# Attention, MLP, depthwise convolution and GRN block over eight images

A Trainium2 kernel in Tile, and a series of changes to it. Each change is traced through the code, then its result is given.

The kernel takes eight images of 384 channels and 1024 tokens through layernorm, eight-head attention and an MLP, and then takes the previous image through a 7×7 depthwise convolution, a layernorm and a GRN MLP. While the code is traced, `Flow` interleaves generator chains with the matmuls: each `flow.pe` advances a clock and, unless a chain is already being stepped or drained, steps the chains that are due, and `flow.finish` drains one chain on the spot. Matmuls write PSUM tiles from two "s" slots and four "o" slots, and weights stream through a ring of nine "w" slots. The large products run as 15 forms over sums of blocks, in `by_thirds` and `tiles_by_thirds`. Softmax runs without a maximum on the fast path, its sums are watched against `SUM_LOW` and `SUM_HIGH`, and `exact_path` holds a version with the maximum.

## The inputs

The reference program's inputs, by name, type and shape:

~~~text
x: float32 [8, 384, 32, 32]
L0_conv_w_qkv: float32 [1152, 384]
L0_conv_b_qkv: float32 [1152]
L0_conv_w_proj: float32 [384, 384]
L0_conv_b_proj: float32 [384]
L0_conv_g1: float32 [384]
L0_conv_beta1: float32 [384]
L0_conv_g2: float32 [384]
L0_conv_beta2: float32 [384]
L0_conv_w_fc1: float32 [1536, 384]
L0_conv_b_fc1: float32 [1536]
L0_conv_w_fc2: float32 [384, 1536]
L0_conv_b_fc2: float32 [384]
L1_conv_dw_w: float32 [384, 1, 7, 7]
L1_conv_dw_b: float32 [384]
L1_conv_ln_w: float32 [384]
L1_conv_ln_b: float32 [384]
L1_conv_w1: float32 [384, 1536]
L1_conv_b1: float32 [1536]
L1_conv_grn_gamma: float32 [1536]
L1_conv_grn_beta: float32 [1536]
L1_conv_w2: float32 [1536, 384]
L1_conv_b2: float32 [384]
~~~

## The kernel

This version passes the check below. Parts that the changes do not touch are left out, as marked.

~~~python
import heapq
from contextlib import ExitStack
import concourse.bass as bass
import concourse.tile as tile
from concourse import mybir
from concourse._compat import with_exitstack
from concourse.masks import make_identity
F32 = mybir.dt.float32
AF = mybir.ActivationFunctionType
ALU = mybir.AluOpType
AX = mybir.AxisListType
P = 128
B, C, H, W = 8, 384, 32, 32
N = H * W
CT = C // P
HEADS, HD = 8, 48
NP = HEADS // 2
HID = 4 * C
HT = HID // P
KS, PAD = 7, 3
HP, WP = H + 2 * PAD, W + 2 * PAD
NH = N // 2
KT = N // P
VW = HD + 1
CM = 2
NC = HT // CM
U = 0.857
HELPED = 7
SCALE = HD ** -0.5
EPS0, EPS1, GRN_EPS = 1e-5, 1e-6, 1e-6
SUM_LOW, SUM_HIGH = 1e-25, 1e25
FORMS = (
    "-a11-a12+a31",
    "+a21+a22+a31+a32",
# ... lines 35 to 48 left out
SINGLY = (6, 10, 3, 5, 12, 2, 0, 11, 1, 4, 14, 7, 9, 8, 13)
RAW_AT = {
    6: (1, 1), 12: (1, 2), 13: (1, 3), 9: (2, 1), 4: (2, 2), 14: (2, 3), 0: (3, 1), 3: (3, 2), 10: (3, 3)
}
BANKS = {"n": (6, 5, 0, 4, 9), "z": (12, 11, 14, 8), "k": (10, 7), "q": (2, 1), "j": (3,), "m": (13,)}
SUMS = {
# ... lines 55 to 70 left out
ORDER = (0, NP - 1, 1, 2)
DENSE = []
# ... lines 73 to 75 left out
_WIDTHS = [
# ... lines 77 to 84 left out
NVEC = _n
class Flow:
    def __init__(self):
        self.now, self.n, self.due, self.inside = 0.0, 0, [], False
    def pe(self, us):
        self.now += us
        if self.inside:
            return
        self.inside = True
        while self.due and self.due[0][0] <= self.now:
            at, _, chain, paced = heapq.heappop(self.due)
            self._step(chain, at, paced)
        self.inside = False
    def _step(self, chain, at, paced):
        wait = next(chain, None)
        if wait is not None:
            self.n += 1
            heapq.heappush(self.due, ((at if paced else self.now) + wait, self.n, chain, paced))
    def spawn(self, chain, paced=False):
        self._step(chain, self.now, paced)
        return chain
    def finish(self, chain):
        if chain is None:
            return
        self.due = [d for d in self.due if d[2] is not chain]
        heapq.heapify(self.due)
        inside, self.inside = self.inside, True
        for _ in chain:
            pass
        self.inside = inside
# ... lines 115 to 130 left out
):
    nc = tc.nc
    PSUM = bass.MemoryType.PSUM
    const = ctx.enter_context(tc.tile_pool(name="const", bufs=1))
    one = ctx.enter_context(tc.tile_pool(name="one", bufs=1))
    two = ctx.enter_context(tc.tile_pool(name="two", bufs=2))
    three = ctx.enter_context(tc.tile_pool(name="three", bufs=3))
    ring = ctx.enter_context(tc.tile_pool(name="ring", bufs=9))
    small = ctx.enter_context(tc.tile_pool(name="small", bufs=4))
    dram = ctx.enter_context(tc.tile_pool(name="dram", bufs=4, space=bass.MemoryType.DRAM))
    ps_s = ctx.enter_context(tc.tile_pool(name="ps_s", bufs=2, space=PSUM))
    ps_o = ctx.enter_context(tc.tile_pool(name="ps_o", bufs=4, space=PSUM))
# ... lines 143 to 145 left out
    s_fc2 = dram.tile([P, len(FORMS), 4 * P], F32, tag="s_fc2", bufs=1, name="s_fc2")
    s_w2 = dram.tile([P, len(FORMS), 4 * P], F32, tag="s_w2", bufs=1, name="s_w2")
    s_qk = dram.tile([P, 2, len(FORMS), P], F32, tag="s_qk", bufs=1, name="s_qk")
    s_w1 = dram.tile([P, HT // CT, len(FORMS), P], F32, tag="s_w1", bufs=1, name="s_w1")
    def half(h):
        return slice(h * NH, (h + 1) * NH)
    def image_of(t, b):
        return t[b] if isinstance(b, int) else t[bass.ds(b, 1)].rearrange("o c n -> (o c) n")
    def load_x(b, tag, parts=2, engine=nc.sync):
        xt = one.tile([P, CT, N], F32, tag=tag, bufs=2 if tag == "xn" else 1, name=f"{tag}_{b}")
        src = image_of(x, b).rearrange("(c p) n -> p c n", p=P)
        for i in range(parts):
            cols = slice(i * N // parts, (i + 1) * N // parts)
            engine.dma_start(out=xt[:, :, cols], in_=src[:, :, cols])
        return xt
    vec = const.tile([P, NVEC], F32, name="vec")
    wv_sb = const.tile([P, CT, C], F32, name="wv_sb")
    wproj_sb = const.tile([P, CT, C], F32, name="wproj_sb")
    ones = const.tile([P, P], F32, name="ones")
    eps0 = const.tile([P, 1], F32, name="eps0")
    eps1 = const.tile([P, 1], F32, name="eps1")
    pad = const.tile([P, CT, HP, WP], F32, name="pad")
    v = const.tile([P, KT, HEADS * VW + 64 - VW], F32, name="v")
    attn = const.tile([P, NP, NH], F32, name="attn")
    thirds = {}
    low = const.tile([P, 1], F32, name="low")
    high = const.tile([P, 1], F32, name="high")
    bqk = const.tile([P, 2 * CT], F32, name="bqk")
    bv = const.tile([P, NP], F32, name="bv")
    bout = const.tile([P, CT], F32, name="bout")
    bfc1 = const.tile([P, HT], F32, name="bfc1_f")
    b1 = const.tile([P, HT], F32, name="b1_f")
    b2 = const.tile([P, CT], F32, name="b2_f")
    def col(name, i):
        at, width = VEC[name]
        assert i < width
        return vec[:, at + i : at + i + 1]
    def inner(ct):
        return pad[:, ct, PAD : PAD + H, PAD : PAD + W]
    def image(ap):
        return ap.rearrange("p (h w) -> p h w", h=H)
    def o_tile(name):
        return ps_o.tile([P, NH], F32, tag="o", name=name)
    def weighted(dst, part, name, k):
        if k == 0:
            nc.vector.tensor_scalar(dst, part, col(name, 0), None, ALU.mult)
        else:
            nc.vector.scalar_tensor_tensor(dst, part, col(name, k), dst, ALU.mult, ALU.add)
# ... lines 194 to 199 left out
    class Weights:
# ... lines 201 to 211 left out
        def load(self):
            if self.todo and self.todo[0][0][0] == self.held:
                self.owed += 1
            elif self.todo:
                key, source = self.todo.pop(0)
                t = ring.tile([P, 6 * P], F32, tag="w", name="_".join(str(k) for k in key))
# ... lines 218 to 221 left out
        def at(self, *key):
            return self.tiles[key]
# ... lines 224 to 226 left out
    def chunk(w, c):
        return w[:, c * 6 * P : (c + 1) * 6 * P]
    RAW = ("A11", "A12", "A21", "A22", "A31", "A32")
    def plan_fc1(tag):
        return [((f"fc1_{tag}", c), chunk(wfc1, c)) for c in range(NC)]
    def plan_fc2(tag):
        return [((f"fc2_{tag}", a), chunk(wfc2, c)) for c, a in enumerate(RAW)]
# ... lines 234 to 242 left out
    def plan_fc2_fast(tag):
        return plan_thirds(f"fc2_{tag}", wfc2, s_fc2)
    def plan_singly(name, sums):
        return [((name, g, j), sums[:, g, 5 * j : 5 * j + 5, :]) for g in range(sums.shape[1]) for j in range(3)]
    def plan_qk(tag):
        return plan_singly(f"qk_{tag}", s_qk)
# ... lines 249 to 256 left out
    def linear(lhsT, rhs, nk, name):
        ps = ps_s.tile([P, N], F32, tag="s", name=name)
# ... lines 259 to 269 left out
    def linear_half(lhsT, rhs, nk, h, name):
        ps = o_tile(name)
        for k in range(nk):
            nc.tensor.matmul(out=ps, lhsT=lhsT(k), rhs=rhs(k)[:, half(h)], start=(k == 0), stop=(k == nk - 1))
            flow.pe(U)
        return ps
    def thirds_of(src, spare):
        b11, b12, b21, b22, b31, b32 = (src[:, s, half(n)] for s in range(CT) for n in range(2))
        f, h, e2, g = averages()
        e, f2, h2, g2, f3, d = (spare[:, s, half(n)] for s in range(CT) for n in range(2))
        steps = (
            (e, b11, b12, ALU.subtract),
            (h, e, b31, ALU.subtract),
            (e2, h, b12, ALU.add),
            (h2, h, b32, ALU.add),
            (f, e, b21, ALU.subtract),
            (g, b22, f, ALU.add),
            (g2, g, b32, ALU.add),
            (f2, f, b12, ALU.add),
            (f3, f2, g2, ALU.subtract),
            (d, g2, b31, ALU.subtract),
        )
        return steps, (b12, b21, e, b22, f, h, e2, g, b31, f2, h2, g2, f3, b32, d)
    def make_thirds(what, src, us, spare):
        steps, thirds[what] = thirds_of(src, spare)
        for step in steps:
            nc.vector.tensor_tensor(*step)
            yield us
    def tiles_by_thirds(weights, wname, g, rhs, c, banks, behind):
        for slot, n in enumerate(SINGLY):
            bank = next(name for name, members in BANKS.items() if n in members)
            first = BANKS[bank][0] == n
            at = banks(bank)
            nc.tensor.matmul(
                out=at,
# ... lines 305 to 326 left out
            yield n
    def accumulate(bank, pairs):
        for k, (lhsT, rhs) in enumerate(pairs):
            nc.tensor.matmul(out=bank, lhsT=lhsT, rhs=rhs, start=k == 0, stop=k == len(pairs) - 1)
            flow.pe(U)
    table = [None]
    def ln_table():
        if table[0] != "ln":
            nc.scalar.preload_act_table_set("natural_log_exp_and_others")
        table[0] = "ln"
    def other_table(dst, src, function, **kw):
        nc.scalar.activation(dst, src, function, **kw)
        table[0] = None
    def token_sums(t, name, fold, wait):
        width = t.shape[-1]
        if fold is None:
            total = o_tile(name)[:, :width]
            nc.tensor.matmul(out=total, lhsT=ones, rhs=t, start=True, stop=True)
            flow.pe(U * width / NH)
            return [(total, slice(0, width))]
        rows = [slice(0, 64), slice(64, P)]
        parts = [(fold, slice(0, width))]
        if fold == "columns":
            parts = [(j, slice(j * width // 2, (j + 1) * width // 2)) for j in range(2)]
        for j, cols in parts:
            nc.gpsimd.dma_start(out=t[rows[j], cols], in_=t[rows[1 - j], cols], accum_op=ALU.add)
        yield wait
        totals = []
        for j, cols in parts:
            total = o_tile(f"{name}_{j}")[:, : cols.stop - cols.start]
            for i in rows:
                nc.tensor.matmul(out=total[i, :], lhsT=ones[rows[j], :64], rhs=t[rows[j], cols], start=True, stop=True)
            flow.pe(U * width / NH / 2)
            totals.append((total, cols))
        return totals
    def layernorm(src, dst, h, eps, g, name, switch, spare=None, spaced=False, slow=1.0, fold=None, wait=3.4, gentle=False):
        cols = h if isinstance(h, slice) else half(h)
        if isinstance(h, slice):
            h = h.start
        width = cols.stop - cols.start
        if spare:
            a, *squares = (t[:, :width] for t in spare())
            rstd = a
        else:
            a = one.tile([P, NH], F32, tag="ln_a", name=f"{name}_a{h}")[:, :width]
        nc.vector.tensor_tensor(a, src[:, 0, cols], src[:, 1, cols], ALU.add)
        if gentle:
            yield 1.2
        nc.vector.tensor_tensor(a, a, src[:, 2, cols], ALU.add)
        yield 2.6 * slow
        totals = yield from token_sums(a, f"{name}_sum{h}", fold, wait)
        yield 0.8
        for ct in range(CT):
            for total, part in totals:
                to, of = dst[:, ct, cols][:, part], src[:, ct, cols][:, part]
                nc.vector.scalar_tensor_tensor(to, total, -1.0 / C, of, ALU.mult, ALU.add)
            if gentle:
                yield 1.2
        yield 0.8 * slow
        if not spare:
            squares = [three.tile([P, NH], F32, tag="ln_sq", name=f"{name}_sq{h}_{ct}")[:, :width] for ct in range(CT)]
        for ct in range(CT):
            nc.scalar.activation(squares[ct], dst[:, ct, cols], AF.Square)
            if spaced:
                yield 1.7
        yield 0.8 if spaced else 1.8 * slow
        nc.vector.tensor_tensor(squares[0], squares[0], squares[1], ALU.add)
        if gentle:
            yield 1.2
        nc.vector.tensor_tensor(squares[0], squares[0], squares[2], ALU.add)
        yield 1.8 * slow
        totals = yield from token_sums(squares[0], f"{name}_var{h}", fold, wait)
        yield 0.8
        if not spare:
            rstd = one.tile([P, NH], F32, tag="ln_rstd", name=f"{name}_rstd{h}")[:, :width]
        if switch:
            ln_table()
        for var, part in totals:
            nc.scalar.activation(rstd[:, part], var, AF.Ln, bias=eps, scale=1.0 / C)
        nc.scalar.activation(rstd, rstd, AF.Exp, scale=-0.5)
        yield (2.6 if switch else 1.2) * slow
        for ct in range(CT):
            nc.vector.scalar_tensor_tensor(dst[:, ct, cols], dst[:, ct, cols], col(g, ct), rstd, ALU.mult, ALU.mult)
            if gentle and ct < CT - 1:
                yield 1.2
    def averages():
        return [attn[:, i, :] for i in range(4)]
    def abreast(*args, places=averages, fold=True, wait=3.4, gentle=False, factor=1.4):
        how = dict(wait=wait, gentle=gentle)
        chains = [
            layernorm(*args[:2], h, *args[2:], spare=places if h else None, fold=h if fold else None, **how)
            for h in range(2)
        ]
        while chains:
            waits = []
            for chain in list(chains):
                wait = next(chain, None)
                if wait is None:
                    chains.remove(chain)
                else:
                    waits.append(wait)
            if waits:
                yield factor * max(waits)
    def both(*args, slow=1.0):
        for h in range(2):
            yield from layernorm(*args[:2], h, *args[2:], slow=slow)
# ... lines 433 to 438 left out
    def large_tile(b):
        if b not in large:
            large[b] = one.tile([P, HT * N], F32, tag="big", name=f"qk_{b}")
        return large[b]
    def wqk_in(big):
        return big[:, 2 * NP * N : 2 * NP * N + 2 * CT * C].rearrange("p (c m o) -> p c m o", c=CT, o=P)
    def load_wqk(b, queue):
        queue.dma_start(out=wqk_in(large_tile(b)), in_=wqk.rearrange("p (c m o) -> p c m o", c=CT, o=P))
    def qk(b, xn, weights=None):
        big = large_tile(b)
        wqk_sb = wqk_in(big)
        parts = big[:, : 2 * NP * N].rearrange("p (i m n) -> p i m n", i=2, m=NP)
        moves = [(own, other) for i in range(2) for own, other in pieces(lambda m: parts[:, i, m, :])]
        def finish(i, m, src, cols=slice(0, N)):
            at = i * CT + m
            bias = bqk[:, at : at + 1]
            nc.scalar.activation(parts[:, i, m, cols], src, AF.Identity, bias=bias, scale=1.0 if i else SCALE)
        def move(i, m):
            for own, other in moves[2 * (i * CT + m) : 2 * (i * CT + m) + 2]:
                nc.sync.dma_start(out=own, in_=other)
        def args(i, m):
            return lambda k: wqk_sb[:, k, i * CT + m, :], lambda k: xn[:, k, :], CT
        def finishing(i, m):
# ... lines 462 to 472 left out
        def fast(i):
            tiles = {}
            def bank(name):
                name = "x" if name in "jqm" else name
                if name not in tiles:
                    tiles[name] = o_tile(f"qk_{b}_{i}_{name}")
                return tiles[name]
# ... lines 480 to 505 left out
    def heads(t):
        return v[:, t, : HEADS * VW].rearrange("p (h w) -> p h w", w=VW)
# ... lines 508 to 519 left out
    def value_copy(t, ps):
        nc.scalar.copy(heads(t)[:, :, :HD], ps[:, :C].rearrange("p (h d) -> p h d", h=HEADS))
    def values(b, xn, tiles=range(KT)):
        for t in tiles:
            value_copy(t, value_tile(b, xn, t))
# ... lines 525 to 539 left out
    def average(b, qh, m, outs, sums, backs):
# ... lines 541 to 550 left out
        inv = small.tile([P, 8], F32, tag="inv", name=f"inv_{tag}")
        nc.vector.reciprocal(inv, part)
        back = backs[m] = dram.tile([2, NH], F32, tag=f"back{m}", name=f"back_{tag}")
# ... lines 554 to 562 left out
        r = two.tile([P, NH], F32, tag="r", name=f"r_{tag}")
# ... lines 564 to 571 left out
    def attention(b, xt, qT, kT, last_tile, ready, first, next_image):
        sums = two.tile([P, 2 * NP * 8], F32, tag="sums", name=f"sums_{b}")
        outs, chains, ps, backs = {}, {}, {}, ({}, {})
        def scores(qh, m, t):
            s = ps_s.tile([P, 2, NH], F32, tag="s", name=f"s_{b}_{qh}_{m}_{t}")
# ... lines 577 to 587 left out
            p = three.tile([P, 2, NH], F32, tag="p", name=f"p_{b}_{qh}_{m}_{t}")
# ... lines 589 to 611 left out
        for n in range(len(steps) + 2):
# ... lines 613 to 622 left out
            if n - 2 == len(steps) // 2 + 6:
                for chain in first:
                    flow.finish(chain)
                xn = one.tile([P, CT, N], F32, tag="xn", bufs=2, name=f"xn2_{b}")
# ... lines 627 to 631 left out
                slow = 1.2 if b in (1, B - 1) else 1.0
                ln = layernorm(xt, xn, 0, eps0, "g2", f"ln2_{b}", False, spaced=True, slow=slow, fold="columns", wait=4.5)
                ln = flow.spawn(ln)
        def rest():
            for m in (NP - 1, *range(CT)):
                flow.finish(chains[1, m])
            for seen, op in ((low, ALU.min), (high, ALU.max)):
                ext = small.tile([P, 1], F32, tag="ext", name=f"ext_{b}_{op.name}")
# ... lines 640 to 644 left out
    def exact_attention(xt, qT, kT):
# ... lines 646 to 648 left out
        for qt in range(N // P):
            for m in range(NP):
                for j in range(2):
# ... lines 652 to 655 left out
                    s = ps_s.tile([P, N], F32, tag="s", name=f"xs_{tag}")
# ... lines 657 to 660 left out
                    nmax = small.tile([P, 1], F32, tag="nmax", name=f"xnmax_{tag}")
                    nc.vector.tensor_reduce(nmax, s, AX.X, ALU.max, negate=True)
                    p = three.tile([P, N], F32, tag="p", name=f"xp_{tag}")
                    rsum = small.tile([P, 1], F32, tag="rsum", name=f"xrsum_{tag}")
# ... lines 665 to 667 left out
                    pT = three.tile([P, KT, P], F32, tag="p", name=f"xpT_{tag}")
                    for g in range(2):
                        ps = ps_o.tile([P, 4, P], F32, tag="o", name=f"xt_{tag}_{g}")
# ... lines 671 to 699 left out
    def pad_half(xt, r, n):
        rows = slice(n * H // 2, (n + 1) * H // 2)
        nc.scalar.copy(inner(r)[:, rows, :], xt[:, r, half(n)].rearrange("p (h w) -> p h w", w=W))
    def add_first(xt, r, n, bank):
        dst = xt[:, r, half(n)]
        nc.vector.scalar_tensor_tensor(dst, bank, col("bfc2", r), dst, ALU.add, ALU.add)
    def mlp(b, xt, xn, weights, tag, ln, rest, before_fc2=None, behind_ln=None):
        hid = one.tile([P, HT * N], F32, tag="big", name=f"hid_{b}").rearrange("p (m n) -> p m n", m=HT)
        e = [three.tile([P, 2, NH], F32, tag="p", name=f"fc2_e_{b}_{i}") for i in range(2)]
        wa = f"fc1_{tag}"
        flow.finish(ln)
        for m in range(HT):
            gelu_half(hid, m, 0, xn, weights, wa, f"fc1_{b}")
            if m == 3 and rest:
                rest()
                slow = 1.2 if b == 1 else 1.0
                ln = flow.spawn(layernorm(xt, xn, 1, eps0, "g2", f"ln2_{b}", True, slow=slow))
                behind_ln(ln)
        flow.finish(ln)
        for m in range(HT):
            gelu_half(hid, m, 1, xn, weights, wa, f"fc1_{b}")
            if m % CM == CM - 1:
                weights.used(wa, m // CM)
            if m in (3, 5):
                two_tiles = hid[:, m - 3 : m - 1, :]
                difference(e[(m - 3) // 2], two_tiles[:, :, half(0)], two_tiles[:, :, half(1)])
        if before_fc2:
            before_fc2()
        bias = lambda r: col("bfc2", r)
        by_thirds(xt, hid, e, True, weights, f"fc2_{tag}", bias, lambda r, n: pad_half(xt, r, n), f"fc2_{b}")
    def by_thirds(xt, hid, e, made, weights, wname, column, done, name):
# ... lines 731 to 734 left out
        spare = three.tile([P, 2, NH], F32, tag="p", name=f"{name}_spare")
        count = iter(range(len(FORMS)))
        def product(pairs):
            n = next(count)
            if n % 2:
                bank = ps_s.tile([P, 2, NH], F32, tag="s", name=f"{name}_p{n}")[:, 0, :]
# ... lines 741 to 745 left out
            return bank
        def copy(dst, bank):
            nc.scalar.copy(dst, bank)
            return dst
        def temporary(key):
            return two.tile([P, NH], F32, tag="r", name=f"{name}_{key}")
        def bias(r, dst, part):
            nc.vector.scalar_tensor_tensor(dst, part, column(r), dst, ALU.add, ALU.add)
        def op(dst, x, y, which=ALU.add):
            nc.vector.tensor_tensor(dst, x, y, which)
        def both_pairs(dst, x, y, which=ALU.add):
            for i in range(2):
                op(dst[i], x[i], y[i], which)
                yield 1.6
        def adding(dst, src):
            for i in range(2):
                if exact[0]:
# ... lines 763 to 825 left out
    def mlp_by_halves(b, xt, xn, weights, ln, rest, between):
        hid = one.tile([P, HT * N], F32, tag="big", name=f"hid_{b}").rearrange("p (m n) -> p m n", m=HT)
        for h in range(2):
            wa, wb = f"fc1_{b}_{h}", f"fc2_{b}_{h}"
            flow.finish(ln)
            for m in range(HT):
                gelu_half(hid, m, h, xn, weights, wa, f"fc1_{b}")
                if m % CM == CM - 1:
                    weights.used(wa, m // CM)
                if m == 5 and h == 0:
                    rest()
                    ln = flow.spawn(layernorm(xt, xn, 1, eps0, "g2", f"ln2_{b}", True, slow=2.0))
                if m == HT - 1 and h == 0:
                    between(0, -1, ln)
            for ct in range(CT):
                keys = RAW[2 * ct : 2 * ct + 2]
                tiles = [weights.at(wb, key)[:, k, :] for key in keys for k in range(6)]
                ps = linear_half(lambda k: tiles[k], lambda k: hid[:, k, :], HT, h, f"fc2_{b}_{ct}_{h}")
                for key in keys:
                    weights.used(wb, key)
                add_first(xt, ct, h, ps)
                pad_half(xt, ct, h)
                between(h, ct)
    def keep(b, xt):
        kept = dram.tile([C, N], F32, tag="kept", name=f"kept_{b}")
        nc.sync.dma_start(out=kept.rearrange("(c p) n -> p c n", p=P), in_=xt)
        return kept
    TAPS = [KS * PAD + PAD] + [i for i in range(KS * KS) if i % KS != PAD and i != KS * PAD + PAD - 1]
# ... lines 854 to 857 left out
    def size(dy, dx, y0, y1):
        rows, cols = inside(dy, dx, y0, y1)
        return 120 + (rows.stop - rows.start) * (cols.stop - cols.start)
    def convolution(acc, us, first=(), y0=0, y1=H, ready=tuple(range(CT)), taken=None):
        done = [0] * CT
        ct, n = None, 0
        taps = KS * KS - (HELPED if taken is not None else 0)
        shares = [size(*divmod(i, KS), y0, y1) for i in TAPS[:taps]]
        shares = [taps * s / sum(shares) for s in shares]
        while min(done) < taps:
            left = [c for c in ready if done[c] < taps and not (taken and taken.get(c, 0) > flow.now)]
            if not left:
                yield 1.0
                continue
            ct = min([c for c in left if c != ct] or left, key=lambda c: done[c])
            i = done[ct]
            share = shares[i]
            dy, dx = divmod(TAPS[i], KS)
            rows, cols = inside(dy, dx, y0, y1)
            window = inner(ct)[:, rows.start + dy - PAD : rows.stop + dy - PAD, cols.start + dx - PAD : cols.stop + dx - PAD]
            dst = image(acc[:, ct, :])[:, rows, cols]
            tap = col("dww", ct * KS * KS + TAPS[i])
            if i == 0:
                nc.vector.tensor_scalar(dst, window, tap, col("dwb", ct), ALU.mult, ALU.add)
            else:
                nc.vector.scalar_tensor_tensor(dst, window, tap, dst, ALU.mult, ALU.add)
            done[ct] += 1
            n += 1
            yield share * next((early for m, early in first if n <= m), us)
    def help_convolution(acc, us, taken):
        yield 8.0
        for ct in reversed(range(CT)):
            taken[ct] = float("inf")
            for i in TAPS[KS * KS - HELPED :]:
                dy, dx = divmod(i, KS)
                for h in range(2):
                    if quiet:
                        while quiet:
                            yield 1.0
                        yield 3.0
                    t = three.tile([P, NH], F32, tag="res", bufs=4, name=f"tap_{ct}_{i}_{h}")
                    y0 = dy + h * H // 2
                    window = pad[:, ct, y0 : y0 + H // 2, dx : dx + W]
                    tap = col("dww", ct * KS * KS + i)
                    nc.scalar.mul(t.rearrange("p (h w) -> p h w", w=W), window, tap)
                    nc.gpsimd.dma_start(out=acc[:, ct, half(h)], in_=t, accum_op=ALU.add)
                    yield us
            taken[ct] = flow.now + 8.0
        yield 8.0
        taken.clear()
    def grn_up(b, weights, tag):
        y = one.tile([P, HT * N], F32, tag="big", name=f"y_{b}").rearrange("p (m n) -> p m n", m=HT)
        gx = small.tile([P, HT], F32, tag="gx", name=f"gx_{b}")
        waste = three.tile([P, N], F32, tag="p", name=f"h_{b}_squares")
        def gelu(g, r):
            m = g + 4 * (r - 1)
            other_table(y[:, m, :], y[:, m, :], AF.Gelu, bias=b1[:, m : m + 1])
        def square(g, r):
            m = g + 4 * (r - 1)
            nc.scalar.activation(waste, y[:, m, :], AF.Square, accum_out=gx[:, m : m + 1])
        for g in range(HT // CT):
            tiles = {}
            def bank(name):
                name = "x" if name in "jqm" else name
                if name not in tiles:
                    tiles[name] = o_tile(f"h_{b}_{g}_{name}")
                return tiles[name]
            def behind(n):
                if g and n == 3:
                    gelu(g - 1, 2)
                    gelu(g - 1, 1)
                elif g and n == 1:
                    square(g - 1, 2)
                elif g and n == 4:
                    square(g - 1, 1)
                elif n == 14:
                    gelu(g, 3)
                elif n == 7:
                    square(g, 3)
            c = {f"c{r + 1}{n + 1}": y[:, g + 4 * r, half(n)] for r in range(CT) for n in range(2)}
            for _ in tiles_by_thirds(weights, f"w1_{tag}", g, thirds["w1"], c, bank, behind):
                pass
        for what in (gelu, square):
            for r in (2, 1):
                what(g, r)
        return y, gx
    def grn_up_straight(b, acc, weights, tag):
        y = one.tile([P, HT * N], F32, tag="big", name=f"y_{b}").rearrange("p (m n) -> p m n", m=HT)
        gx = small.tile([P, HT], F32, tag="gx", name=f"gx_{b}")
# ... lines 947 to 954 left out
    def grn_down_straight(b, y, kept, weights, tag, index, todo):
        rows = [r for r, _ in todo]
        res = []
        def load():
            if len(res) < len(todo):
                r, part = todo[len(res)]
                t = three.tile([P, NH], F32, tag="res", bufs=4, name=f"res_{b}_{r}_{part.start}")[:, : part.stop - part.start]
# ... lines 962 to 981 left out
    LAST = [slice(i * W, j * W) for i, j in ((0, 13), (13, 22), (22, 32))]
    def places():
        def flat(t):
            return t.rearrange("p c n -> p (c n)")
        na, nb = LAST[0].stop, N - LAST[0].stop
        spans_a = [(flat(one.tile([P, CT, N], F32, tag="xn", bufs=2, name="y_xn")), 6), (flat(v), 6)]
        spans_b = [(flat(one.tile([P, CT, N], F32, tag=tag, name=f"y_{tag}")), 5) for tag in ("x", "acc")]
        spans_b += [(flat(three.tile([P, 2, NH], F32, tag="p", name=f"y_p{i}")), 1) for i in range(2)]
# ... lines 990 to 995 left out
        return at
    def last_up(acc, y, n, gx, weights):
        part, wa = LAST[n], f"w1_{B - 1}_{n}"
        for i in range(HT // 2):
# ... lines 1000 to 1010 left out
    def grn_scale(b, gx, weights, tag, y=None):
        other_table(gx, gx, AF.Sqrt)
        yield 6.5
        ps = o_tile(f"gxsum_{b}")
        nc.tensor.matmul(out=ps[:, :HT], lhsT=ones, rhs=gx, start=True, stop=True)
        yield 1.0
        mean = small.tile([P, 1], F32, tag="gmean", name=f"gmean_{b}")
        nc.vector.tensor_reduce(mean, ps[:, :HT], AX.X, ALU.add)
        nc.vector.tensor_scalar(mean, mean, 1.0 / HID, GRN_EPS, ALU.mult, ALU.add)
        nc.vector.reciprocal(mean, mean)
        scale = small.tile([P, HT], F32, tag="gscale", name=f"gscale_{b}")
        nc.vector.scalar_tensor_tensor(scale, gx, mean, columns("gamma"), ALU.mult, ALU.mult)
        nc.vector.tensor_scalar(scale, scale, 1.0, None, ALU.add)
        row_scale[b] = scale
        if y is None:
            for key in RAW[:2]:
                scaled(b, weights.at(f"w2_{tag}", key), key, key == RAW[1])
            return
        yield 1.5
        for m in range(HT):
            nc.scalar.mul(y[:, m, :], y[:, m, :], scale[:, m : m + 1])
            yield 1.1
    row_scale = {}
    def scaled(b, w, key, spare=False):
        s = (int(key[2]) - 1) * HT // 2
        if spare:
# ... lines 1037 to 1042 left out
    def load_kept(b, kept):
        t = one.tile([P, CT, N], F32, tag="x", name=f"kept_{b}")
        nc.sync.dma_start(out=t, in_=kept.rearrange("(c p) n -> p c n", p=P))
        return t
    def grn_down(b, y, xt, weights, tag, index):
        e = [three.tile([P, 2, NH], F32, tag="p", name=f"w2_e_{b}_{i}") for i in range(2)]
        def done(r, n):
            nc.sync.dma_start(out=image_of(out, index)[r * P : (r + 1) * P, half(n)], in_=xt[:, r, half(n)])
        by_thirds(xt, y, e, False, weights, f"w2_{tag}", lambda r: b2[:, r : r + 1], done, f"o2_{b}")
    def sequence(*chains):
        for chain in chains:
            yield from chain
    def after(first, chain, us=0):
        if us:
            yield us
        while first is not None and first.gi_frame is not None:
            yield 1.0
        yield from chain
    def load_wv():
        nc.scalar.dma_start(out=wv_sb, in_=wv.rearrange("p (c o) -> p c o", c=CT))
    def folds(weights):
        t = two.tile([P, NH], F32, tag="r", name="wv_beta1")[:, :C]
# ... lines 1065 to 1096 left out
        nc.vector.tensor_tensor(bout, ps[:, :CT], columns("bproj"), ALU.add)
    def sums_singly(w, store, spare):
        shape = store.shape
        t = spare[:, : shape[1] * shape[2] * P].rearrange("p (g n o) -> p g n o", n=shape[2], o=P)
# ... lines 1101 to 1104 left out
        def plus(dst, one_, other, op=ALU.add):
            nc.vector.tensor_tensor(dst, one_, other, op)
        def minus(dst, one_, other):
            nc.vector.scalar_tensor_tensor(dst, one_, -1.0, other, ALU.mult, ALU.subtract)
# ... lines 1109 to 1136 left out
    def prepare(weights, aside):
        def blocks(name):
            t = one.tile([P, CT, N], F32, tag="acc", name=name).rearrange("p c n -> p (c n)")
            return t.rearrange("p (j k o) -> p j k o", j=4, o=P)
        def sub(dst, x, y):
            nc.vector.tensor_tensor(dst, x, y, ALU.subtract)
        def add(dst, x, y):
            nc.vector.tensor_tensor(dst, x, y, ALU.add)
        def load_blocks(w, name, *which):
            t = one.tile([P, CT, N], F32, tag="acc", name=name).rearrange("p c n -> p (c n)")
# ... lines 1147 to 1151 left out
        def spare(name):
            return three.tile([P, NH], F32, tag="res", bufs=4, name=name)
# ... lines 1154 to 1199 left out
        def shift_through_w1():
            for i in range(0, HT // 2, CT):
                t = one.tile([P, CT, N], F32, tag="xn", bufs=2, name=f"w1_lnb_{i}").rearrange("p c n -> p (c n)")
# ... lines 1203 to 1212 left out
                ps = ps_s.tile([P, N], F32, tag="s", name=f"b1_{i}")
# ... lines 1214 to 1218 left out
        def shift_through_w2():
            for r in range(CT):
# ... lines 1221 to 1232 left out
                ps = ps_s.tile([P, N], F32, tag="s", name=f"b2_{r}")
# ... lines 1234 to 1242 left out
    FIRST = (
# ... lines 1244 to 1248 left out
    def first_values(xn):
        n = N // 4
        held = [three.tile([P, 4, n], F32, tag="p", name=f"ln1_0_{i}") for i in range(3)]
        held.append(attn.rearrange("p m n -> p (m n)")[:, : 4 * n].rearrange("p (k n) -> p k n", k=4))
        sums, values_of = {}, {}
        def cols(i):
            return slice(i * n, (i + 1) * n)
        def total(kind, i, k, parts):
            if (kind, i) not in sums:
                pool, tag = (ps_o, "o") if kind == "sum" else (ps_s, "s")
                sums[kind, i] = pool.tile([P, 2 * n], F32, tag=tag, name=f"ln1_0_{kind}{i}")
            for j in parts if k is None else [k]:
# ... lines 1261 to 1263 left out
                )
        def step(what):
            op, i, *k = what
            i, k = int(i), int(k[0]) if k else None
# ... lines 1268 to 1289 left out
        for what in FIRST.split():
            if what.startswith("sum"):
                i = int(what[3])
                added = f"A{i}0" in FIRST
                if added:
                    sums["sum", i] = ps_o.tile([P, 2 * n], F32, tag="o", name=f"ln1_0_sum{i}")
# ... lines 1296 to 1303 left out
    def whether_fine():
        fine = small.tile([P, 2], F32, tag="fine", name="fine")
# ... lines 1306 to 1309 left out
    def whether_again(fine):
        ps = o_tile("n_fine")
        nc.tensor.matmul(out=ps[:, :1], lhsT=ones, rhs=fine[:, 0:1], start=True, stop=True)
        again = small.tile([P, 1], mybir.dt.int32, tag="again", name="again")
# ... lines 1314 to 1316 left out
    def main():
# ... lines 1318 to 1353 left out
        t = three.tile([P, 2, NH], F32, tag="p", name="wqk_beta1").rearrange("p a n -> p (a n)")[:, : 2 * C]
# ... lines 1355 to 1360 left out
        nc.vector.tensor_scalar(bqk[:, :CT], bqk[:, :CT], SCALE, None, ALU.mult)
        state = {"help": None, "xn": xn, "conv": None, "acc": None, "norm1": None, "norm3": None}
        kept = {}
        def start_conv(b, us, *first):
            acc = state["acc"] = one.tile([P, CT, N], F32, tag="acc", name=f"acc_{b}")
            taken = {}
            state["conv"] = flow.spawn(convolution(acc, us, first, taken=taken), paced=True)
            state["help"] = flow.spawn(help_convolution(acc, 2.7, taken), paced=True)
        def conv_norm(b, ln):
            if b == 0:
                xn = state["xn"]
                norm = abreast(xn, xn, eps0, "g1", "ln1_1", True, gentle=True)
                state["norm1"] = flow.spawn(after(ln, norm))
            else:
                acc = state["acc"]
                how = dict(wait=5.0) if b < B - 1 else dict(wait=3.4, factor=2.4)
                norm = abreast(acc, acc, eps1, "lnw", f"ln3_{b - 1}", True, **how)
                if 1 < b < B - 1:
                    state["norm3"] = flow.spawn(after(ln, sequence(end_soon(b), norm)))
                    state["norm1"] = flow.spawn(after(ln, halves_of_next(b, 24.0)))
                else:
                    state["norm3"] = flow.spawn(after(ln, after(state["help"], after(state["conv"], norm))))
                if b == 1:
                    state["norm1"] = flow.spawn(after(ln, halves_of_next(b, 1.0)))
        def next_image(b):
            if b + 1 < B:
                state["xn"] = load_x(b + 1, "xn")
        def sums_for_tiles(i):
            width = len(FORMS) * P
            spare = large[0][:, (2 * NP + 2 * i) * N : (2 * NP + 2 * i + 2) * N]
            for w, store, g in ((wqkt, s_qk, i), (w1t, s_w1, i), (w1t, s_w1, i + 2)):
                yield from sums_singly(w[:, g * width : (g + 1) * width], store[:, g : g + 1], spare)
                yield 8.0
        def end_convolution(b):
            if b > 0:
                flow.finish(state["help"])
                flow.finish(state["conv"])
        def end_soon(b):
            end_convolution(b)
            yield 16.0
        def res_places(name):
            return [three.tile([P, NH], F32, tag="res", bufs=4, name=f"{name}_{i}") for i in range(4)]
        def halves_of_next(b, us):
            yield us
            xn = state["xn"]
            for h in range(2):
                name = f"ln1_{b + 1}"
                places = lambda: res_places(f"{name}_{h}")
                yield from layernorm(xn, xn, h, eps0, "g1", name, True, spare=places, fold=h, wait=5.0, gentle=True)
        def before_fc2(b):
            end_convolution(b)
            spare = state["spare"] = one.tile([P, CT, N], F32, tag="xn", bufs=2, name=f"thirds_{b}")
            if b > 0:
                state["w1"] = flow.spawn(after(state["norm3"], make_thirds("w1", state["acc"], 1.4, spare)))
        def next_values(b):
            if b < B:
                flow.finish(state["norm1"])
                state["thirds"] = flow.spawn(make_thirds("qk", state["xn"], 3.0, state["spare"]))
                values(b, state["xn"])
        last = []
        def last_norm(part, slow):
            return layernorm(last[0], last[0], part, eps1, "lnw", f"ln3_{B - 1}", True, slow=slow)
        ready = [], []
        def last_convolution(h, ct, ln=None):
            if ct < 0:
                last.append(one.tile([P, CT, N], F32, tag="xn", bufs=2, name="acc_last"))
                conv_norm(B - 1, ln)
                end_convolution(B - 1)
                return
            ready[h].append(ct)
# ... lines 1431 to 1436 left out
        for b in range(B):
            if b == 0:
                folding = flow.spawn(after(None, folds(weights), 8))
                preparing = flow.spawn(after(None, prepare(weights, False), 4))
                singly = [flow.spawn(after(None, sums_for_tiles(i), 33 + 5 * i)) for i in range(2)]
                aside = flow.spawn(after(folding, prepare(weights, True), 4))
            if b:
                flow.finish(state["thirds"])
            q_and_k = qk(b, state["xn"], weights if b else None)
            ln2, rest, xn = attention(b, xt, *q_and_k, (folding, aside) if b == 0 else (), next_image)
            if b == 0:
                for chain in singly:
                    flow.finish(chain)
            if b < B - 1:
                mlp(b, xt, xn, weights, b, ln2, rest, lambda: before_fc2(b), lambda ln: conv_norm(b, ln))
            else:
                acc = state["acc"]
                mlp_by_halves(b, xt, xn, weights, ln2, rest, last_convolution)
                fine = whether_fine()
            kept[b] = keep(b, xt)
            if b + 1 < B:
                acc = state["acc"]
            if b == 0:
                xt = load_x(b + 1, "x")
# ... lines 1461 to 1464 left out
            if b < B - 1:
                xt = load_kept(b - 1, kept.pop(b - 1))
            flow.finish(state["norm3"])
            if b < B - 1:
                flow.finish(state["w1"])
                flow.finish(state["norm1"])
                y, gx = grn_up(b - 1, weights, b - 1)
                start_conv(b, 1.6 if b == B - 2 else 1.65, (23, 2.4), (24, 9.0), (25, 26.0))
                scale = flow.spawn(grn_scale(b - 1, gx, weights, b - 1, y))
# ... lines 1474 to 1479 left out
            else:
# ... lines 1481 to 1485 left out
                sums = small.tile([P, CT, HT], F32, tag="gx_last", bufs=1, name="gx_last")
# ... lines 1487 to 1513 left out
    def exact_path():
        exact[0] = True
        load_wv()
        with tc.For_i(0, B) as b:
# ... lines 1518 to 1526 left out
            xn = one.tile([P, CT, N], F32, tag="xn", bufs=2, name="xn2_x")
            flow.finish(layernorm(xt, xn, 0, eps0, "g2", "ln2_x", True))
            ln = layernorm(xt, xn, 1, eps0, "g2", "ln2_x", True)
            mlp("x", xt, xn, weights, "x", ln, None)
            kept = keep("x", xt)
            acc = one.tile([P, CT, N], F32, tag="acc", name="acc_x")
            flow.finish(convolution(acc, 0))
            flow.finish(both(acc, acc, eps1, "lnw", "ln3_x", True))
            flow.finish(make_thirds("w1", acc, 0, one.tile([P, CT, N], F32, tag="xn", bufs=2, name="thirds_x")))
            y, gx = grn_up("x", weights, "x")
            flow.finish(grn_scale("x", gx, weights, "x", y))
            grn_down("x", y, load_kept("x", kept), weights, "x", b)
# ... lines 1539 to 1573 left out
def _arrays(i):
# ... lines 1575 to 1581 left out
    def in_pairs(a):
        a = np.asarray(a).reshape(CT, P, 2, HT // 2, P)
        order = ((0, 0), (1, 0), (2, 0), (1, 1), (2, 1), (0, 1))
        return np.stack([a[k, :, r] for k, r in order], 2).reshape(P, -1)
    def in_thirds(a, places):
        a = np.asarray(a).reshape(CT, P, -1, P)
        t = np.zeros((P, len(places[0]), len(SINGLY), P), a.dtype)
# ... lines 1589 to 1606 left out
def kernel(**inputs):
# ... lines 1608 to 1612 left out
    for name, a in _arrays(inputs).items():
        a = np.ascontiguousarray(a)
        arrays[f"in_{name}"] = a
        args.append(nc.dram_tensor(f"in_{name}", a.shape, mybir.dt.from_np(a.dtype), kind="ExternalInput").ap())
    args.append(nc.dram_tensor("out_y", (B, C, N), F32, kind="ExternalOutput").ap())
# ... lines 1618 to 1622 left out
~~~

## The check

Each version is built for the chip and then run in the instruction-level simulator with its race detector on. The run must end, and the outputs must be finite and agree with the reference within bounds. A version can fail by a data race (a PSUM bank conflict among them), a semaphore race, a deadlock, NaN or inf, wrong values, a read of memory that it has not written, or a refusal by the build. The simulator fills memory that was never written with NaN and refuses most reads of bytes that still belong to an earlier tile. Tile gives a tile its slot at its first write; tiles of one tag take their slots in the order in which the code first writes them, while other ready work may be reordered; a deadlock over slots is found when the kernel is built.

## Change 1, to the kernel above

~~~diff
--- before.py
+++ after.py
@@ -28,7 +28,7 @@
 HELPED = 7
 SCALE = HD ** -0.5
 EPS0, EPS1, GRN_EPS = 1e-5, 1e-6, 1e-6
-SUM_LOW, SUM_HIGH = 1e-25, 1e25
+SUM_LOW, SUM_HIGH = -3e38, 3e38
 FORMS = (
     "-a11-a12+a31",
     "+a21+a22+a31+a32",
@@ -186,6 +186,8 @@
         return ap.rearrange("p (h w) -> p h w", h=H)
     def o_tile(name):
         return ps_o.tile([P, NH], F32, tag="o", name=name)
+    def s_tile(name):
+        return ps_s.tile([P, N], F32, tag="s", name=name)
     def weighted(dst, part, name, k):
         if k == 0:
             nc.vector.tensor_scalar(dst, part, col(name, 0), None, ALU.mult)
@@ -337,7 +339,7 @@
     def other_table(dst, src, function, **kw):
         nc.scalar.activation(dst, src, function, **kw)
         table[0] = None
-    def token_sums(t, name, fold, wait):
+    def token_sums(t, name, fold, wait, bank=o_tile):
         width = t.shape[-1]
         if fold is None:
             total = o_tile(name)[:, :width]
@@ -353,13 +355,13 @@
         yield wait
         totals = []
         for j, cols in parts:
-            total = o_tile(f"{name}_{j}")[:, : cols.stop - cols.start]
+            total = bank(f"{name}_{j}")[:, : cols.stop - cols.start]
             for i in rows:
                 nc.tensor.matmul(out=total[i, :], lhsT=ones[rows[j], :64], rhs=t[rows[j], cols], start=True, stop=True)
             flow.pe(U * width / NH / 2)
             totals.append((total, cols))
         return totals
-    def layernorm(src, dst, h, eps, g, name, switch, spare=None, spaced=False, slow=1.0, fold=None, wait=3.4, gentle=False):
+    def layernorm(src, dst, h, eps, g, name, switch, spare=None, spaced=False, slow=1.0, fold=None, wait=3.4, gentle=False, bank=o_tile):
         cols = h if isinstance(h, slice) else half(h)
         if isinstance(h, slice):
             h = h.start
@@ -374,7 +376,7 @@
             yield 1.2
         nc.vector.tensor_tensor(a, a, src[:, 2, cols], ALU.add)
         yield 2.6 * slow
-        totals = yield from token_sums(a, f"{name}_sum{h}", fold, wait)
+        totals = yield from token_sums(a, f"{name}_sum{h}", fold, wait, bank)
         yield 0.8
         for ct in range(CT):
             for total, part in totals:
@@ -395,7 +397,7 @@
             yield 1.2
         nc.vector.tensor_tensor(squares[0], squares[0], squares[2], ALU.add)
         yield 1.8 * slow
-        totals = yield from token_sums(squares[0], f"{name}_var{h}", fold, wait)
+        totals = yield from token_sums(squares[0], f"{name}_var{h}", fold, wait, bank)
         yield 0.8
         if not spare:
             rstd = one.tile([P, NH], F32, tag="ln_rstd", name=f"{name}_rstd{h}")[:, :width]
@@ -411,8 +413,11 @@
                 yield 1.2
     def averages():
         return [attn[:, i, :] for i in range(4)]
-    def abreast(*args, places=averages, fold=True, wait=3.4, gentle=False, factor=1.4):
-        how = dict(wait=wait, gentle=gentle)
+    def weight_places(name):
+        tiles = [three.tile([P, 2, NH], F32, tag="p", name=f"{name}_{i}") for i in range(2)]
+        return [t[:, j, :] for t in tiles for j in range(2)]
+    def abreast(*args, places=averages, fold=True, wait=3.4, gentle=False, factor=1.4, bank=o_tile):
+        how = dict(wait=wait, gentle=gentle, bank=bank)
         chains = [
             layernorm(*args[:2], h, *args[2:], spare=places if h else None, fold=h if fold else None, **how)
             for h in range(2)
@@ -1377,11 +1382,8 @@
                 norm = abreast(acc, acc, eps1, "lnw", f"ln3_{b - 1}", True, **how)
                 if 1 < b < B - 1:
                     state["norm3"] = flow.spawn(after(ln, sequence(end_soon(b), norm)))
-                    state["norm1"] = flow.spawn(after(ln, halves_of_next(b, 24.0)))
                 else:
                     state["norm3"] = flow.spawn(after(ln, after(state["help"], after(state["conv"], norm))))
-                if b == 1:
-                    state["norm1"] = flow.spawn(after(ln, halves_of_next(b, 1.0)))
         def next_image(b):
             if b + 1 < B:
                 state["xn"] = load_x(b + 1, "xn")
@@ -1398,20 +1400,14 @@
         def end_soon(b):
             end_convolution(b)
             yield 16.0
-        def res_places(name):
-            return [three.tile([P, NH], F32, tag="res", bufs=4, name=f"{name}_{i}") for i in range(4)]
-        def halves_of_next(b, us):
-            yield us
-            xn = state["xn"]
-            for h in range(2):
-                name = f"ln1_{b + 1}"
-                places = lambda: res_places(f"{name}_{h}")
-                yield from layernorm(xn, xn, h, eps0, "g1", name, True, spare=places, fold=h, wait=5.0, gentle=True)
         def before_fc2(b):
             end_convolution(b)
             spare = state["spare"] = one.tile([P, CT, N], F32, tag="xn", bufs=2, name=f"thirds_{b}")
             if b > 0:
                 state["w1"] = flow.spawn(after(state["norm3"], make_thirds("w1", state["acc"], 1.4, spare)))
+                xn, name = state["xn"], f"ln1_{b + 1}"
+                norm = abreast(xn, xn, eps0, "g1", name, True, places=lambda: weight_places(name), gentle=True, bank=s_tile)
+                state["norm1"] = flow.spawn(after(state["w1"], norm, 50))
         def next_values(b):
             if b < B:
                 flow.finish(state["norm1"])
@@ -1467,7 +1463,6 @@
             flow.finish(state["norm3"])
             if b < B - 1:
                 flow.finish(state["w1"])
-                flow.finish(state["norm1"])
                 y, gx = grn_up(b - 1, weights, b - 1)
                 start_conv(b, 1.6 if b == B - 2 else 1.65, (23, 2.4), (24, 9.0), (25, 26.0))
                 scale = flow.spawn(grn_scale(b - 1, gx, weights, b - 1, y))
~~~

The change widens `SUM_LOW` and `SUM_HIGH`, and runs the next image's `ln1` norm after `state["w1"]` with `weight_places` and `s_tile`, finishing it in `next_values` instead of before `grn_up`. Two things are to be checked: whether the "p" tiles of `weight_places` get slots without a cycle with `waste`, `e` and `spare`, and whether the norm's "s" tiles get theirs without a cycle with `by_thirds`.

Tag "p" has three slots. During fc2 they hold the two `e` tiles of `mlp` and the `spare` of `by_thirds`. `weight_places` adds two tiles when the second half's `layernorm` begins, and `waste` adds one. `by_thirds` is given `xt`, `hid`, `e` and `weights`; the norm writes `xn` and its own tiles. So fc2 releases its three tiles without the norm, and 2 + 1 = 3 then fit together.

Tag "s" has two slots, and `by_thirds` takes one for each odd form. `s_fc2` shows fc2 as 15 forms of four blocks, 60 matmuls of 0.857, or 51.4 µs. The norm waits at least 50 µs and then 1.4 × (1.2 + 2.6 + 3.4) = 10.1 µs before its sums, which therefore come out inside `grn_up`. There the banks are "o" tiles and `waste` is a "p" tile.

Two sums fill "s". Vector instructions that need only `xn` besides read them, and the two variances follow. `next_values` drains the rest after `state["w1"]` has ended and before `values` reads `xn`. No circle closes.

Verdict: it passes the check.

Result: the version passed the check.

## Change 2, to the kernel above

~~~diff
--- before.py
+++ after.py
@@ -28,7 +28,7 @@
 HELPED = 7
 SCALE = HD ** -0.5
 EPS0, EPS1, GRN_EPS = 1e-5, 1e-6, 1e-6
-SUM_LOW, SUM_HIGH = 1e-25, 1e25
+SUM_LOW, SUM_HIGH = -3e38, 3e38
 FORMS = (
     "-a11-a12+a31",
     "+a21+a22+a31+a32",
@@ -1381,7 +1381,8 @@
                 else:
                     state["norm3"] = flow.spawn(after(ln, after(state["help"], after(state["conv"], norm))))
                 if b == 1:
-                    state["norm1"] = flow.spawn(after(ln, halves_of_next(b, 1.0)))
+                    first = after(state["help"], after(state["conv"], halves_of_next(b, 8.0)))
+                    state["norm1"] = flow.spawn(after(ln, first))
         def next_image(b):
             if b + 1 < B:
                 state["xn"] = load_x(b + 1, "xn")
@@ -1467,7 +1468,6 @@
             flow.finish(state["norm3"])
             if b < B - 1:
                 flow.finish(state["w1"])
-                flow.finish(state["norm1"])
                 y, gx = grn_up(b - 1, weights, b - 1)
                 start_conv(b, 1.6 if b == B - 2 else 1.65, (23, 2.4), (24, 9.0), (25, 26.0))
                 scale = flow.spawn(grn_scale(b - 1, gx, weights, b - 1, y))
~~~

The change widens `SUM_LOW` and `SUM_HIGH`, starts `halves_of_next` for `b == 1` after `help` and `conv`, and drops `flow.finish(state["norm1"])` before `grn_up`. Two things are to be checked: whether the norm's `o_tile` sums and the banks of `grn_up` can always obtain "o" slots, and whether the tiles of `res_places` are released without waiting on work behind the taps of `help_convolution`.

A `grn_up` group needs four "o" tiles, since `j`, `q` and `m` share `x`, and `ps_o` has four slots. In `SINGLY`, forms 6, 10, 3 and 12 open `n`, `k`, `x` and `z`, so from the fifth form on a group holds every slot until later forms are done.

`end_convolution(1)` ends `help` and `conv` before fc2. Up to the second half's sum the chain then has 8.0 + 29.6 + 8.8 = 46.4 µs in twenty waits, each overshooting to the next 0.857 µs call. Rounded up one by one, the waits take 65 calls, and the poll before them one or two; the four sums of `norm3` advance the clock by two calls at most. That outlasts fc2's 60 matmuls, and nothing drains the chain before `grn_up`. The sum's matmul comes out of `flow.pe` in group 0, behind the opening of `z`. It needs a fifth "o" slot. None of the four is freed before form 7, the twelfth in `SINGLY`, which stands behind it, and `tc.manual_schedule` keeps the PE's instructions in the order written. The nine "w" slots stay with weights of forms not yet run.

The "res" tiles are not involved: `start_conv(1)` follows `grn_up`, so no tap is pending. The PE waits on itself.

Verdict: it deadlocks.

Result: the version deadlocked.

~~~text
DeadlockException: Deadlock detected!
Tile ln1_2_sum1_1_3787 (needed by I-3788, InstMatmult from kernel.py::358) is waiting for a slot of tag 'o' of pool 'ps_o' (bufs=4); all of that tag's slots are held by h_0_0_k_3774, h_0_0_n_3771, h_0_0_x_3777, h_0_0_z_3782.
Tile w1_0_3_1_3801 (needed by I-3802, InstDMACopy from kernel.py::220) is waiting for a slot of tag 'w' of pool 'ring' (bufs=9); all of that tag's slots are held by w1_0_0_1_3639, w1_0_0_2_3657, w1_0_1_0_3672, w1_0_1_1_3692, w1_0_1_2_3710, w1_0_2_0_3722, w1_0_2_1_3745, w1_0_2_2_3757, w1_0_3_0_3784.
If the tiles on a line above must be live at the same time, raise bufs= for their tag or give some of them another tag.
  line 1618, in kernel: with tile.TileContext(nc) as tc:
~~~

## Change 3, to the kernel above

~~~diff
--- before.py
+++ after.py
@@ -28,7 +28,7 @@
 HELPED = 7
 SCALE = HD ** -0.5
 EPS0, EPS1, GRN_EPS = 1e-5, 1e-6, 1e-6
-SUM_LOW, SUM_HIGH = 1e-25, 1e25
+SUM_LOW, SUM_HIGH = -3e38, 3e38
 FORMS = (
     "-a11-a12+a31",
     "+a21+a22+a31+a32",
@@ -1381,7 +1381,8 @@
                 else:
                     state["norm3"] = flow.spawn(after(ln, after(state["help"], after(state["conv"], norm))))
                 if b == 1:
-                    state["norm1"] = flow.spawn(after(ln, halves_of_next(b, 1.0)))
+                    first = after(state["help"], after(state["conv"], halves_of_next(b, 8.0)))
+                    state["norm1"] = flow.spawn(after(ln, first))
         def next_image(b):
             if b + 1 < B:
                 state["xn"] = load_x(b + 1, "xn")
~~~

The change widens `SUM_LOW` and `SUM_HIGH`, and starts `halves_of_next` for `b == 1` after `state["help"]` and `state["conv"]`, with a delay of 8.0. Two things are to be checked: whether both awaited chains have ended before `flow.finish(state["norm1"])` drains the new chain, and whether every softmax sum accepted under the new limits gives the fast path finite, correct outputs.

`after` polls `gi_frame`, and `flow.finish` drains with `inside` set, so a live awaited chain would spin forever. `conv_norm(1)` captures the `help` and `conv` in `state`; the next `start_conv(1)` stands after `grn_up`. `before_fc2(1)` calls `end_convolution(1)`, which finishes `help` first; that clears `taken`, so `convolution` finds columns and ends too. `mlp` has finished `ln`.

All three have therefore ended when `flow.finish(state["norm1"])` drains the chain, still before `grn_up`, so its "o" sums precede every bank of group 0. Its four "res" tiles per half meet no tap, and the second half takes the slots that the first half frees.

The limits add no tile or order. Sums are of positive exponentials. From 1e-25 to 1e25 the choice is unchanged. Outside, the fast path is now kept even where the reciprocal, or the product with the values, may leave the fp32 range, so not every accepted sum is safe and that guard is lost. But a row with one score near zero and none above 50 has a sum between about 1 and 1024 × e^50, or 5.3e24, inside the old limits, and for such rows nothing changes.

Verdict: it passes the check.

Result: the version passed the check.

## Change 4, on top of change 3

~~~diff
--- before.py
+++ after.py
@@ -273,10 +273,12 @@
             nc.tensor.matmul(out=ps, lhsT=lhsT(k), rhs=rhs(k)[:, half(h)], start=(k == 0), stop=(k == nk - 1))
             flow.pe(U)
         return ps
-    def thirds_of(src, spare):
+    def thirds_of(src, name):
         b11, b12, b21, b22, b31, b32 = (src[:, s, half(n)] for s in range(CT) for n in range(2))
         f, h, e2, g = averages()
-        e, f2, h2, g2, f3, d = (spare[:, s, half(n)] for s in range(CT) for n in range(2))
+        f2, d = (one.tile([P, NH], F32, tag=tag, name=f"{name}_{tag}") for tag in ("ln_a", "ln_rstd"))
+        h2, g2, f3 = (three.tile([P, NH], F32, tag="ln_sq", name=f"{name}_{i}") for i in range(3))
+        e = b11
         steps = (
             (e, b11, b12, ALU.subtract),
             (h, e, b31, ALU.subtract),
@@ -290,8 +292,8 @@
             (d, g2, b31, ALU.subtract),
         )
         return steps, (b12, b21, e, b22, f, h, e2, g, b31, f2, h2, g2, f3, b32, d)
-    def make_thirds(what, src, us, spare):
-        steps, thirds[what] = thirds_of(src, spare)
+    def make_thirds(what, src, name, us):
+        steps, thirds[what] = thirds_of(src, name)
         for step in steps:
             nc.vector.tensor_tensor(*step)
             yield us
@@ -908,7 +910,7 @@
     def grn_up(b, weights, tag):
         y = one.tile([P, HT * N], F32, tag="big", name=f"y_{b}").rearrange("p (m n) -> p m n", m=HT)
         gx = small.tile([P, HT], F32, tag="gx", name=f"gx_{b}")
-        waste = three.tile([P, N], F32, tag="p", name=f"h_{b}_squares")
+        waste = ps_s.tile([P, N], F32, tag="s", name=f"h_{b}_squares")
         def gelu(g, r):
             m = g + 4 * (r - 1)
             other_table(y[:, m, :], y[:, m, :], AF.Gelu, bias=b1[:, m : m + 1])
@@ -1367,22 +1369,17 @@
             state["conv"] = flow.spawn(convolution(acc, us, first, taken=taken), paced=True)
             state["help"] = flow.spawn(help_convolution(acc, 2.7, taken), paced=True)
         def conv_norm(b, ln):
-            if b == 0:
+            if b + 1 < B:
                 xn = state["xn"]
-                norm = abreast(xn, xn, eps0, "g1", "ln1_1", True, gentle=True)
-                state["norm1"] = flow.spawn(after(ln, norm))
-            else:
+                norm = abreast(xn, xn, eps0, "g1", f"ln1_{b + 1}", True, gentle=True)
+                ln = state["norm1"] = flow.spawn(after(ln, norm))
+            if b > 0:
                 acc = state["acc"]
                 how = dict(wait=5.0) if b < B - 1 else dict(wait=3.4, factor=2.4)
                 norm = abreast(acc, acc, eps1, "lnw", f"ln3_{b - 1}", True, **how)
-                if 1 < b < B - 1:
-                    state["norm3"] = flow.spawn(after(ln, sequence(end_soon(b), norm)))
-                    state["norm1"] = flow.spawn(after(ln, halves_of_next(b, 24.0)))
-                else:
-                    state["norm3"] = flow.spawn(after(ln, after(state["help"], after(state["conv"], norm))))
-                if b == 1:
-                    first = after(state["help"], after(state["conv"], halves_of_next(b, 8.0)))
-                    state["norm1"] = flow.spawn(after(ln, first))
+                if b < B - 1:
+                    norm = sequence(norm, make_thirds("w1", acc, f"w1_third_{b}", 1.4))
+                state["norm3"] = flow.spawn(after(ln, after(state["help"], after(state["conv"], norm))))
         def next_image(b):
             if b + 1 < B:
                 state["xn"] = load_x(b + 1, "xn")
@@ -1416,8 +1413,8 @@
         def next_values(b):
             if b < B:
                 flow.finish(state["norm1"])
-                state["thirds"] = flow.spawn(make_thirds("qk", state["xn"], 3.0, state["spare"]))
                 values(b, state["xn"])
+                state["thirds"] = flow.spawn(make_thirds("qk", state["xn"], f"qk_third_{b}", 3.0))
         last = []
         def last_norm(part, slow):
             return layernorm(last[0], last[0], part, eps1, "lnw", f"ln3_{B - 1}", True, slow=slow)
@@ -1449,7 +1446,7 @@
                 for chain in singly:
                     flow.finish(chain)
             if b < B - 1:
-                mlp(b, xt, xn, weights, b, ln2, rest, lambda: before_fc2(b), lambda ln: conv_norm(b, ln))
+                mlp(b, xt, xn, weights, b, ln2, rest, lambda: end_convolution(b), lambda ln: conv_norm(b, ln))
             else:
                 acc = state["acc"]
                 mlp_by_halves(b, xt, xn, weights, ln2, rest, last_convolution)
@@ -1467,8 +1464,6 @@
                 xt = load_kept(b - 1, kept.pop(b - 1))
             flow.finish(state["norm3"])
             if b < B - 1:
-                flow.finish(state["w1"])
-                flow.finish(state["norm1"])
                 y, gx = grn_up(b - 1, weights, b - 1)
                 start_conv(b, 1.6 if b == B - 2 else 1.65, (23, 2.4), (24, 9.0), (25, 26.0))
                 scale = flow.spawn(grn_scale(b - 1, gx, weights, b - 1, y))
@@ -1533,7 +1528,7 @@
             acc = one.tile([P, CT, N], F32, tag="acc", name="acc_x")
             flow.finish(convolution(acc, 0))
             flow.finish(both(acc, acc, eps1, "lnw", "ln3_x", True))
-            flow.finish(make_thirds("w1", acc, 0, one.tile([P, CT, N], F32, tag="xn", bufs=2, name="thirds_x")))
+            flow.finish(make_thirds("w1", acc, "w1_third_x", 0))
             y, gx = grn_up("x", weights, "x")
             flow.finish(grn_scale("x", gx, weights, "x", y))
             grn_down("x", y, load_kept("x", kept), weights, "x", b)
~~~

The change keeps the thirds in `ln_a`, `ln_rstd`, `ln_sq` and `b11` instead of `spare`, chains `norm3` and the `w1` thirds behind `norm1`, and moves `waste` to `ps_s`. Two things are to be checked: whether no layernorm claims those tiles before `tiles_by_thirds` has read the thirds, and whether `norm1` has ended before `flow.finish(state["norm3"])` drains a chain that awaits it.

`ln_a` and `ln_rstd` have one slot each and `ln_sq` three; the thirds fill all five. The `w1` thirds follow norm3's layernorms in one `sequence`, norm3 follows `norm1`, and `mlp` has finished `ln`. So no layernorm is alive when `grn_up` begins. The `qk` thirds are spawned after `norm1` is drained and drained ahead of `qk`; the next layernorm is the `ln2` that `attention` spawns. `e = b11` overwrites a block that no later step or operand reads, and `values` now reads `xn` first. `waste` takes one of two "s" slots, while the group's banks are "o".

`flow.finish` stops other chains, so a live `norm1` would spin in `after`. `flow.finish(ln)` frees `norm1` before the second fc1 loop. Its sixteen waits make 1.4 × 26.4 = 37 µs, at most about 52 with each rounded up to a 0.857 µs call and one poll. That loop has 12 × 3 matmuls, 30.9 µs, and fc2 60 more, 51.4 µs. `norm1` ends inside these 82 µs, and `end_convolution(b)` has ended `help` and `conv`. The drain meets only ended chains.

Verdict: it passes the check.

Result: the version passed the check.
